# A change to a kernel

A Trainium2 kernel in raw Bass. Each change is traced through the code before it is run; then its result is given, and at the end why.

## The kernel

This version passes the check below. Parts that the changes do not touch are left out, as marked.

~~~python
import concourse.bass as bass
from concourse import mybir
from contextlib import ExitStack
P = 128
ALU = mybir.AluOpType
ACT = mybir.ActivationFunctionType
AX = mybir.AxisListType
F32 = mybir.dt.float32
F32R = mybir.dt.float32r
BF16 = mybir.dt.bfloat16
I32 = mybir.dt.int32
U32 = mybir.dt.uint32
U8 = mybir.dt.uint8
RMAX = bass.bass_isa.ReduceOp.max
QUAD = 4
GROUP = 16
# ... lines 17 to 24 left out
def gnn_four_layers_kernel(nc, t, out):
    N, D = t["x"].shape
    E = t["src"].shape[0]
    REL = t["L0_gnn_rel_emb"].shape[0]
    RSHIFT = 19
    RECIP = -(-(1 << RSHIFT) // (-(-N // P)))
    NT = -(-N // P)
# ... lines 32 to 43 left out
    with ExitStack() as ctx:
        def sb(name, shape, dt, c=ctx):
            return c.enter_context(nc.sbuf_tensor(name, shape, dt))
        def sem(name, c=ctx):
            return c.enter_context(nc.semaphore(name))
        def ps(name, shape, c, dt=F32):
            return c.enter_context(nc.psum_tensor(name, shape, dt))
# ... lines 51 to 56 left out
        def equal(v, o, pairs, n, w, at=0):
# ... lines 58 to 64 left out
        def by_sixteens(rows):
            whole = rows // 16 * 16
            return [(0, whole)] + ([(whole, rows)] if rows > whole else [])
        def apart(eng):
            eng.sem_inc(passed, 1)
        iota_f = sb("iota_f", [P, P], F32)
        iota_b = sb("iota_b", [P, 2 * P], BF16)
        ident_f = sb("ident_f", [P, P], F32)
# ... lines 73 to 78 left out
        B = sb("B", [P, NT, P], F32)
        terms_at = nc.sbuf_base
        SUMS_BYTES = -(-NT * XW * 4 // 32) * 32
        ROW = 2 * P + 2
        terms = sb("terms", [P, (SUMS_BYTES + NT * ROW * 4) // 2], BF16)
        X = terms[:, 0:NT * 3 * P].rearrange("p (t s d) -> p t s d", s=3, d=P)
# ... lines 85 to 88 left out
        with ExitStack() as c1:
# ... lines 90 to 92 left out
            earlier = sb("earlier", [P, QUAD, P], F32, c1)
            before = earlier[:, QUAD - 1, :]
            after = sb("after", [P, P], F32, c1)
# ... lines 96 to 99 left out
            own = sb("own", [P, COLS], F32, c1)
            bucket = sb("bucket", [NT, NT], F32, c1)
            key = sb("key", [P, COLS + GROUP], F32, c1)
            rec = early[:, 0:(COLS + GROUP) * REC // 2].bitcast(F32).rearrange("p (c w) -> p c w", w=REC // 4)
            null = sb("null", [P, 8 * GROUP, REC // 4], F32, c1)
            run = sb("run", [NT, 2, 2, NT], F32, c1)
# ... lines 106 to 109 left out
            loads = sem("loads", c1)
            ends = sem("ends", c1)
            pads = sem("pads", c1)
            consts = sem("consts", c1)
# ... lines 114 to 119 stand in the diff
            pdst = sb("pdst", [P, COLS], I32, c0)
            esrc = sb("esrc", [P, COLS], I32, c0)
            edst = sb("edst", [P, COLS], I32, c0)
            ety2 = sb("ety2", [P, COLS], I32, c0)
            ety64 = sb("ety64", [P, COLS], I32, c0)
            ew = sb("ew", [P, COLS], F32, c0)
            with nc.Block() as block:
                full = E // COLS
                rest = E - full * COLS
                def load_edges(eng, tl, name, done):
                    for a, b in by_sixteens(full):
                        eng.dma_start(tl[a:b, :], t[name][a * COLS:b * COLS].rearrange("(p c) -> p c", c=COLS)).then_inc(done, 16)
                    if rest:
                        eng.dma_start(tl[full:full + 1, 0:rest], t[name][full * COLS:E].rearrange("(p c) -> p c", p=1)).then_inc(done, 16)
                LOAD = 16 * (len(by_sixteens(full)) + (1 if rest else 0))
                @block.scalar
                def _(act):
                    act.wait_ge(pads, 5)
                    for tl, name in ((ety2, "edge_type_2"), (ety64, "edge_type_64"), (ew, "edge_weight")):
                        load_edges(act, tl, name, loads)
                @block.sync
                def _(sp):
# ... lines 142 to 147 stand in the diff
                    step = 8 * GROUP
                    n = 0
                    for a in range(0, NREC, step):
# ... lines 151 to 156 stand in the diff
                            base=PAD, channel_multiplier=0).then_inc(pads, 1)
                    gp.iota(edst[:, :].rearrange("p (a b) -> p a b", a=PADS), pattern=[[1, PADS], [0, COLS // PADS]],
                            base=PAD, channel_multiplier=0).then_inc(pads, 1)
                    gp.iota(iota_f[:, :], pattern=[[1, P]], base=0, channel_multiplier=0,
                            allow_small_or_imprecise_dtypes=True).then_inc(consts, 1)
                    gp.iota(iota_b[:, :], pattern=[[1, 2 * P]], base=0, channel_multiplier=0,
                            allow_small_or_imprecise_dtypes=True).then_inc(consts, 1)
                    gp.iota(bucket[:, :], pattern=[[1, NT]], base=0, channel_multiplier=NT,
                            allow_small_or_imprecise_dtypes=True).then_inc(consts, 1)
                    for m, v in ((ident_f, 0.0), (ident_b, 0.0), (earlier.rearrange("p k n -> p (k n)"), 1.0), (after, 1.0)):
                        gp.memset(m[:, :], v).then_inc(pool_step, 1)
                    gp.memset(ones_f[:, :], 1.0).then_inc(consts, 1)
                    gp.memset(zero_b[:, :], 0.0).then_inc(consts, 1)
                    gp.memset(one_b[:, :], 1.0).then_inc(consts, 1)
# ... lines 171 to 176 stand in the diff
                    gp.affine_select(out=before, in_=before, compare_op=ALU.is_gt, fill=0.0,
                                     base=0, pattern=[[-1, P]], channel_multiplier=1).then_inc(consts, 1)
                    gp.affine_select(out=after[:, :], in_=after[:, :], compare_op=ALU.is_gt, fill=0.0,
                                     base=0, pattern=[[1, P]], channel_multiplier=-1).then_inc(consts, 1)
                @block.vector
                def _(v):
                    n = [0]
                    def link(ins):
                        n[0] += 1
                        ins.then_inc(prep, 1)
                        v.wait_ge(prep, n[0])
                    v.memset(ety2[:, :], 0).then_inc(pads, 1)
                    v.memset(ety64[:, :], 0).then_inc(pads, 1)
                    v.memset(ew[:, :], 0.0).then_inc(pads, 1)
                    link(v.memset(null[:, :, :], 0.0))
                    v.memset(null_h[:, :, H_DL:H_DL + 2], -1.0).then_inc(null_ok, 1)
                    v.memset(null_h[:, :, H_SL:H_SL + 2], -1.0).then_inc(null_ok, 1)
                    for a in (td_b, ts64_b, key):
                        link(v.memset(a[:, COLS:COLS + GROUP], 0.0))
                    for a in (ts_p, td_p):
                        link(v.memset(a[:, COLS:COLS + GROUP, :], 0.0))
                    link(v.memset(rec[:, COLS:COLS + GROUP, :], 0.0))
                    v.wait_ge(ends, 2 * LOAD)
                    def place_and_tile(p, e):
                        link(v.tensor_scalar(p[:, :], e[:, :], float(RECIP), None, ALU.mult))
                        link(v.tensor_scalar(p[:, :], p[:, :], RSHIFT, None, ALU.logical_shift_right))
                        link(v.scalar_tensor_tensor(out=e[:, :], in0=p[:, :], scalar=-float(NT), in1=e[:, :], op0=ALU.mult, op1=ALU.add))
                    place_and_tile(psrc, esrc)
                    link(v.tensor_copy(ts_p[:, 0:COLS, :], twice(esrc[:, :], COLS)))
                    place_and_tile(pdst, edst)
                    link(v.tensor_copy(td_p[:, 0:COLS, :], twice(edst[:, :], COLS)))
                    v.wait_ge(consts, 12)
            with ExitStack() as c2:
                pH = ps("pH", [NT, 512], c2)
                pB = ps("pB", [P, 512], c2)
# ... lines 212 to 215 left out
                incl = sb("incl", [NT, NT], F32, c2)
                hot = sem("hot", c2)
                filled = sem("filled", c2)
# ... lines 219 to 224 stand in the diff
                    def _(v):
                        def onehots(g_first, par):
                            cols = bass.ds(g_first, GROUP)
# ... lines 228 to 234 left out
                        v.tensor_scalar(rec_8[:, 0:COLS, B_REL], ety64[:, :], 0.0, float(REL - 1), ALU.max, ALU.min)
                        v.wait_ge(filled, 3)
                        v.tensor_tensor(key[:, 0:COLS], key[:, 0:COLS], edst[:, :], ALU.add)
                        v.scalar_tensor_tensor(out=own[:, :], in0=edst[:, :], scalar=float(P), in1=own[:, :], op0=ALU.mult, op1=ALU.add)
                        v.wait_ge(counted, 2 * HN + 3)
                        n = [0]
                        def link(ins):
                            n[0] += 1
                            ins.then_inc(ostep, 1)
                            v.wait_ge(ostep, n[0])
# ... lines 245 to 248 left out
                        link(v.tensor_tensor(cnt[:, :], incl[:, :], cnt[:, :], ALU.subtract))
                        link(v.tensor_tensor(cnt[:, :], cnt[:, :], bucket[:, :], ALU.subtract))
                        v.wait_ge(tri_done, 2)
                        link(v.tensor_scalar(cnt[:, :], cnt[:, :], pB[0:NT, 0:1], float(BUCKETS - 1), ALU.add, ALU.add))
                        link(v.tensor_scalar(run[:, :, 1, :], cnt[:, :].unsqueeze(1).broadcast_to([NT, 2, NT]),
                                             float(P), None, ALU.mult))
                        link(v.tensor_copy(n_over[:, :], pB[0:1, 8:9]))
                    @block.scalar
                    def _(act):
                        act.activation(key[:, 0:COLS], esrc[:, :], ACT.Copy, scale=64.0).then_inc(filled, 1)
                        act.activation(own[:, :], esrc[:, :], ACT.Copy, scale=float(NT * P)).then_inc(filled, 1)
                        act.activation(ts64_b[:, 0:COLS], esrc[:, :], ACT.Copy, scale=64.0).then_inc(filled, 1)
                        act.activation(td_b[:, 0:COLS], edst[:, :], ACT.Copy)
                        act.activation(rec_h[:, 0:COLS, H_SL:H_SL + 2], twice(psrc[:, :], COLS), ACT.Copy)
# ... lines 263 to 273 stand in the diff
                                for k in range(GROUP):
                                    mm = pe.matmul(pH[:, 0:NT], hts[:, par, k, 0:NT], htd[:, par, k, 0:NT], start=False, stop=False, skip_group_check=True)
                                mm.then_inc(counted, 1)
                        pe.matmul(pH[:, 0:NT], zero_b[:, 0:NT], zero_b[:, 0:NT], start=False, stop=True, skip_group_check=True).then_inc(counted, 1)
                        pe.wait_ge(ostep, 5)
                        pe.matmul(pB[0:NT, 0:1], after[0:NT, 0:NT], incl[:, NT - 1:NT], start=True, stop=True).then_inc(tri_done, 1)
                        pe.matmul(pB[0:1, 8:9], incl[:, NT - 1:NT], ones_f[0:NT, 0:1], start=True, stop=True).then_inc(tri_done, 1)
            c0.close()
            with ExitStack() as c2:
# ... lines 283 to 286 left out
                s_deg = sem("s_deg", c2)
                hT = sb("hT", [NT, 2, QUAD, P], F32, c2)
                junk = sb("junk", [P, 2, QUAD, QUAD * P], F32, c2)
# ... lines 290 to 297 left out
                pK = [ps(f"pK{i}", [P, 512], c2) for i in range(2)]
                pT = [ps(f"pT{i}", [P, 512], c2) for i in range(2)]
                pG = [ps(f"pG{i}", [P, 512], c2) for i in range(2)]
                pR = ps("pR", [P, 512], c2)
                DEPTH = 2
# ... lines 303 to 305 left out
                s_ht = sem("s_ht", c2)
                s_run = sem("s_run", c2)
                s_look = sem("s_look", c2)
                s_rank = sem("s_rank", c2)
                s_base = sem("s_base", c2)
# ... lines 311 to 336 stand in the diff
                        v.sem_inc(s_rank, DEPTH)
                        v.sem_inc(s_base, DEPTH)
                        def hot(g, par):
                            cols = bass.ds(g * GROUP, GROUP)
# ... lines 341 to 344 left out
                        def places(g, par, hf):
                            h = 2 * g + hf
                            mine = slice(hf * HALF, (hf + 1) * HALF)
                            cols = bass.ds(g * GROUP + hf * HALF, HALF)
                            v.wait_ge(s_base, (h + 1) * (HALF // QUAD) + 2)
                            v.tensor_reduce(base[:, mine, :], prod[:, mine, :, :], AX.X, ALU.add).then_inc(s_pos, 1)
# ... lines 351 to 353 left out
                            v.scalar_tensor_tensor(out=far[:, mine], in0=base[:, mine, 0], scalar=float(P), in1=base[:, mine, 1],
                                                   op0=ALU.is_ge, op1=ALU.mult).then_inc(s_pos, 1)
# ... lines 356 to 360 left out
                            v.tensor_scalar(posl[:, mine], pos[:, mine], P - 1, None, ALU.bitwise_and).then_inc(s_pos, 1)
                            v.tensor_scalar(posh[:, mine], pos[:, mine], 7, None, ALU.logical_shift_right).then_inc(s_pos, 1)
                            v.wait_ge(s_pos, h * 8 + 7)
# ... lines 364 to 369 stand in the diff
                                g = 2 * i + par
                                for w in range(GROUP // QUAD):
                                    q = g * (GROUP // QUAD) + w
                                    v.wait_ge(s_turned, q + 1)
                                    for k in range(QUAD):
                                        col = w * QUAD + k
# ... lines 376 to 381 stand in the diff
                                    if w % 2 == 1:
                                        places(g, par, w // 2)
                                    if w == 1:
                                        hot(g + 1, 1 - par)
                        v.wait_ge(s_deg, 1)
                        v.tensor_copy(dego[:, :], pR[0:NT, NTE:NTE + P]).then_inc(s_deg, 1)
                        v.wait_ge(s_deg, 3)
                        v.tensor_scalar(degs[:, :], pG[0][:, 0:NT], 1.0, None, ALU.add).then_inc(s_deg, 1)
                        v.wait_ge(s_deg, 5)
                        v.reciprocal(deg_out[:, :], degs[:, :]).then_inc(s_deg, 1)
                        n = [0]
                        def link(ins):
                            n[0] += 1
                            ins.then_inc(s_link, 1)
# ... lines 396 to 421 stand in the diff
                        pe.matmul(pR[0:NT, 0:2 * P], zero_b[:, 0:NT], iota_b[:, :], start=True, stop=False, skip_group_check=True)
                        def keys_and_turn(q, w, par, g):
                            pe.wait_ge(s_rank, q + 1)
                            for k in range(QUAD):
                                col = g * GROUP + w * QUAD + k
                                for part, st in ((ts64_b, True), (td_b, False)):
                                    pe.matmul(pK[w % 2][:, k * P:(k + 1) * P], part[:, bass.ds(col, 1)].broadcast_to([P, P]), ident_b[:, :], start=st, stop=not st)
                            pe.wait_ge(s_ht, q + 1)
# ... lines 430 to 435 stand in the diff
                            for par in range(2):
                                g = 2 * i + par
                                for w in range(GROUP // QUAD):
                                    q = g * (GROUP // QUAD) + w
                                    pe.wait_ge(s_run, q + 1)
                                    for k in range(QUAD):
                                        pe.matmul(pR[0:NT, 0:NTE + P], hts[:, par, w * QUAD + k, 0:NT], htd[:, par, w * QUAD + k, :], start=False, stop=False, skip_group_check=True)
                                    if w + 1 < GROUP // QUAD:
# ... lines 444 to 446 left out
                                        keys_and_turn(q + 1, 0, 1 - par, g + 1)
                                    pe.wait_ge(s_ht, q + 3)
                                    pe.wait_ge(s_base, q + 1)
# ... lines 450 to 490 stand in the diff
                                for w in range(GROUP // QUAD):
                                    q = g * (GROUP // QUAD) + w
                                    act.wait_ge(s_turned, q + 1)
# ... lines 494 to 525 stand in the diff
                            for k in range(g * HALF, (g + 1) * HALF):
                                gp.indirect_dma_start(rec_d, bass.IndirectOffsetOnAxis(ap=idx[:, k:k + 1], axis=0), rec[:, k, :], None).then_inc(s_sent[g % 2], 16)
                        gp.wait_ge(s_sent[0], 2 * NG2 * 16 * HALF)
                        gp.wait_ge(s_sent[1], 2 * NG2 * 16 * HALF)
# ... lines 530 to 533 left out
        A = sb("A", [P, NT, XW], F32)
# ... lines 535 to 574 left out
        def aggregate_shared(mode, name, acc):
            by_source = mode in ("relation", "typed")
            wide = 2 * P if by_source else P
# ... lines 578 to 580 left out
            with ExitStack() as c:
# ... lines 582 to 597 left out
                with nc.Block() as block:
                    if mode == "relation":
                        @block.sync
                        def _(sp):
                            sp.wait_ge(s_block, 16)
                            sp.dma_start(recs[:, :, :], records[:, 0:RC, :]).then_inc(s_recs, 16)
                        @block.gpsimd
                        def _(gp):
                            gp.memset(acc[:, :, :], 0.0).then_inc(s_clear, 1)
                    @block.vector
                    def _(v):
                        v.sem_inc(s_acc, 2 * PAIR)
# ... lines 610 to 612 left out
                        def codes(o):
# ... lines 614 to 620 left out
                            if mode == "typed":
                                v.scalar_tensor_tensor(out=over_rel[:, :, :], in0=twice(over_8[:, :, B_TYPE], NOB), scalar=float(P), in1=osl,
                                                       op0=ALU.mult, op1=ALU.add).then_inc(s_codes, 1)
# ... lines 624 to 648 left out
                        def add(o, j):
                            for par in range(2):
# ... lines 651 to 653 left out
                                for k in range(PAIR):
                                    v.wait_ge(s_acc, (g + 2) * PAIR + k)
                                    dst = acc[:, bass.ds(bs[k], 1), 0:width].rearrange("p a w -> p (a w)")
                                    ins = v.tensor_tensor(dst, dst, pO[par][:, k, 0:width], ALU.add)
                                    if mode == "typed":
# ... lines 659 to 661 left out
                                        ins = v.tensor_tensor(number, number, pC[par][:, k, 0:1], ALU.add)
# ... lines 663 to 687 left out
                    def _(act):
                        act.sem_inc(s_cs, DEPTH)
                        def evacuate(g, par):
                            act.wait_ge(s_c, g + 3)
                            act.wait_ge(s_o, g + 1)
                            act.activation(Cs[:, par, :, :], pC[par][:, :, :], ACT.Copy).then_inc(s_cs, 1)
                        act.dma_start(over[:, :, :], records[:, BUCKETS:BUCKETS + NOB, :]).then_inc(s_block, 16)
                        count = act.value_load(n_over[0:1, 0:1], min_val=0, max_val=NOV)
                        def block_of_chunks(o):
                            if not isinstance(o, int):
                                act.wait_ge(s_acc, 2 * PAIR + o * NOB)
                                act.dma_start(over[:, :, :], records[:, bass.ds(o * NOB + BUCKETS, NOB), :]).then_inc(s_block, 16)
# ... lines 700 to 715 left out
                    def _(pe):
                        pe.sem_inc(s_c, DEPTH)
                        pe.sem_inc(s_o, DEPTH)
                        def table(g, par):
# ... lines 720 to 723 left out
                            for k in range(PAIR):
                                if by_source:
                                    mm = pe.matmul(pC[par][:, k, 0:P], h1[:, par, k, 0:P], h2[:, par, k, :], start=True, stop=True)
                                    if mode == "relation":
                                        mm = pe.matmul(pC[par][:, k, P:2 * P], h3[:, par, k, :], h2[:, par, k, :], start=True, stop=True)
                                    else:
                                        mm = pe.matmul(pC[par][:, k, P:2 * P], h1[:, par, k, P:2 * P], h2[:, par, k, :], start=True, stop=True)
                                else:
                                    mm = pe.matmul(pC[par][:, k, :], h2[:, par, k, :], h1[:, par, k, :], start=True, stop=True)
                            mm.then_inc(s_c, 1)
                        count = pe.value_load(n_over[0:1, 0:1], min_val=0, max_val=NOV)
                        def block_of_chunks(o):
                            pe.wait_ge(s_codes, o * CONV + CONV)
                            apart(pe)
                            with pe.Fori(0, NJ) as j:
                                i = o * NJ + j
                                with pe.If(i * (2 * PAIR) < count):
                                    table(2 * i, 0)
                                    table(2 * i + 1, 1)
                                    for par in range(2):
# ... lines 744 to 747 left out
                                        for k in range(PAIR):
# ... lines 749 to 751 left out
                                            if mode == "weighted":
                                                mm = pe.matmul(o_k, Cs[:, par, k, :], A[:, bass.ds(As[k], 1), :].rearrange("p a w -> p (a w)"), start=True, stop=True)
                                            elif mode == "typed":
                                                for h in range(2):
                                                    for s in range(2):
                                                        mm = pe.matmul(pO[par][:, k, h * P:(h + 1) * P], Cs[:, par, k, h * P:(h + 1) * P],
                                                                       Xr[:, bass.ds(As[k], 1), s * P:(s + 1) * P].rearrange("p a w -> p (a w)"), start=(s == 0), stop=(s == 1))
                                                mm = pe.matmul(pC[par][:, k, 0:2], Cs[:, par, k, P:2 * P], Xr[:, 0, 2 * P:ROW], start=True, stop=True)
                                            elif mode == "plain":
                                                for s in range(2):
                                                    mm = pe.matmul(o_k, Cs[:, par, k, 0:P], Xr[:, bass.ds(As[k], 1), s * P:(s + 1) * P].rearrange("p a w -> p (a w)"),
                                                                   start=(s == 0), stop=(s == 1))
                                            else:
                                                for s in range(3):
                                                    mm = pe.matmul(o_k, Cs[:, par, k, 0:P], X[:, bass.ds(As[k], 1), s, :].rearrange("p a w -> p (a w)"),
                                                                   start=(s == 0), stop=(s == 2 and not by_source))
                                                if mode == "relation":
                                                    for s in range(3):
                                                        mm = pe.matmul(o_k, Cs[:, par, k, P:2 * P], relx[:, s, :], start=False, stop=(s == 2))
# ... lines 771 to 777 left out
        def aggregate_own(mode, name, acc, k):
# ... lines 779 to 784 left out
            NHB = 4 if mode == "relation" else 2
            AHEAD = 3 if mode == "relation" else 2
            nW, nB, nV = len(WEIGHTS[k]), len(BIASES[k]), len(VECTORS[k])
            with ExitStack() as c:
# ... lines 789 to 819 left out
                WT = sb(f"nWT{name}", [P, nW, P], F32, c) if nW else None
# ... lines 821 to 830 left out
                xT = sb(f"nxT{name}", [P, QUAD, P], F32, c) if nW else None
                wnat = xT[:, 0:nW, :] if nW else None
# ... lines 833 to 856 left out
                SUMS = len(pO)
# ... lines 858 to 860 left out
                s_load = sem(f"n_load{name}", c) if k < 4 else None
# ... lines 862 to 871 left out
                s_bare, s_term, s_wt = [sem(f"{n}{name}", c) if k == 2 else None for n in ("t_bare", "t_term", "t_wt")]
# ... lines 873 to 895 left out
                with nc.Block() as block:
                    @block.sync
                    def _(sp):
# ... lines 899 to 920 left out
                        if k == 4:
                            last = P - 1
# ... lines 923 to 935 left out
                    if k in (1, 2):
                        @block.gpsimd
                        def _(gp):
                            if mode == "weighted":
                                for i in range(NT):
                                    w = recs[:, i * NT:(i + 1) * NT, F_W]
                                    if i >= 2:
                                        gp.wait_ge(s_hot, (i - 1) * NQ)
                                    gp.tensor_copy(wt[:, i % 2, :, 0, :], twice(w, NT)).then_inc(s_term, 1)
                                    gp.wait_ge(s_term, 3 * i + 1)
                                    if i >= 1:
                                        gp.wait_ge(s_wt, i)
                                    gp.tensor_tensor(wrest, w, wt[:, i % 2, :, 0, 0], ALU.subtract).then_inc(s_term, 1)
                                    gp.wait_ge(s_term, 3 * i + 2)
                                    gp.tensor_copy(wt[:, i % 2, :, 1, :], twice(wrest, NT)).then_inc(s_term, 1)
                                    gp.wait_ge(s_term, 3 * i + 3)
                                    gp.tensor_tensor(wt[:, i % 2, :, 2, :], twice(wrest, NT), wt[:, i % 2, :, 1, :], ALU.subtract).then_inc(s_wt, 1)
                            gp.wait_ge(s_o, NT * U + PRE)
                            gp.memset(A1 if k == 1 else A[:, :, :], 0.0).then_inc(s_wiped, 1)
                            if k == 2:
                                gp.wait_ge(s_step, (NB - 1) * STEPS[k] + 3)
                                gp.memset(A1, 0.0).then_inc(s_wiped, 1)
                            gp.wait_ge(s_wiped, 1 if k == 1 else 3)
                    @block.vector
                    def _(v):
# ... lines 961 to 969 left out
                        def make(i, q):
# ... lines 971 to 980 left out
                            if mode == "weighted":
# ... lines 982 to 987 left out
                                ins = v.tensor_tensor(h1[:, par, 0:n, :, :].rearrange("p n s (a b) -> p n s a b", b=2),
# ... lines 989 to 1012 left out
                        def take(i):
# ... lines 1014 to 1017 left out
                            else:
# ... lines 1019 to 1028 left out
                                ins = v.tensor_tensor(dst, dst, total[:, 0, :], ALU.add)
                                if mode == "typed":
                                    ins = v.tensor_tensor(A1[:, i, 0:P], A1[:, i, 0:P], total[:, 1, :], ALU.add)
# ... lines 1032 to 1073 left out
                        def node(m, tl, q):
# ... lines 1075 to 1209 left out
                            if k == 3:
# ... lines 1211 to 1218 left out
                                if at == (0, 5):
                                    after()
                                    for j in range(G7):
                                        ins = v.scalar_tensor_tensor(out=sqr[:, j, :], in0=vec[:, 1, :], scalar=A1[:, m * G7 + j, P:P + 1], in1=sqr[:, j, :],
# ... lines 1223 to 1304 left out
                    def _(act):
# ... lines 1306 to 1396 left out
                        def batch(o, m):
                            for tl in range(G7):
                                i = o * G7 + tl
                                for u in range(U):
                                    n = cut[u + 1] - cut[u]
                                    if mode == "typed":
                                        G = i * U + u
# ... lines 1404 to 1445 left out
                    def _(pe):
                        pe.sem_inc(s_c, PRE)
                        pe.sem_inc(s_o, PRE)
                        def table(i, u):
                            G = i * U + u
# ... lines 1451 to 1453 left out
                            for j in range(cut[q + 1] - cut[q]):
                                if mode == "weighted":
                                    for s in range(3):
                                        mm = pe.matmul(pC[u % 2][:, j, :], bare[G % 3][:, j, 0, :], h1[:, q % NHB, j, s, :], start=s == 0, stop=s == 2)
# ... lines 1458 to 1460 left out
                                mm = pe.matmul(pC[u % 2][:, j, :], lhsT, rhs, start=True, stop=True)
# ... lines 1462 to 1598 left out
                    def _(v):
                        v.tensor_reduce(gm[:, 0, :], q.rearrange("p t h -> p h t"), AX.X, ALU.max).then_inc(s_gm, 1)
                        v.wait_ge(s_gp, 1)
                        v.tensor_tensor(q, q, gm[:, 1, :].unsqueeze(1).broadcast_to([P, NT, HEADS]), ALU.subtract).then_inc(s_e, 1)
                        v.wait_ge(s_ex, 1)
                        h = A[:, :, 0:P].rearrange("p t (h d) -> p t h d", h=HEADS)
                        v.tensor_tensor(h, h, q.unsqueeze(3).broadcast_to([P, NT, HEADS, DV]), ALU.mult).then_inc(s_e, 1)
                    @block.gpsimd
                    def _(gp):
                        gp.wait_ge(s_gm, 1)
                        gp.partition_all_reduce(gm[:, 1, :], gm[:, 0, :], P, RMAX).then_inc(s_gp, 1)
                    @block.scalar
                    def _(act):
                        act.wait_ge(s_e, 1)
                        act.activation(q, q, ACT.Exp).then_inc(s_ex, 1)
# ... lines 1614 to 1619 left out
                    def _(v):
                        v.tensor_scalar(high[:, :, :].bitcast(I32), A[:, T, 0:P].bitcast(I32), -(1 << 12), None, ALU.bitwise_and).then_inc(s_r, 1)
                        v.wait_ge(s_r, NB)
                        v.tensor_tensor(Xr[:, T, P:2 * P], A[:, T, 0:P], high[:, :, :], ALU.subtract).then_inc(s_x1, 1)
                    @block.scalar
                    def _(act):
                        act.wait_ge(s_r, NB)
                        act.activation(Xr[:, T, 0:P], high[:, :, :], ACT.Copy).then_inc(s_x0, 1)
# ... lines 1628 to 1657 left out
~~~

## The check

Each version is built for the chip and then run in the instruction-level simulator with its race detector on. The run must end, and the outputs must be finite and agree with the reference within bounds. A version can fail by a data race, a semaphore race, a deadlock, NaN or inf, wrong values, a read of memory that it has not written, or a refusal by the build. The simulator fills memory that was never written with NaN and refuses most reads of bytes that still belong to an earlier tile.

## Change 1, to the kernel above

~~~diff
--- before.py
+++ after.py
@@ -114,6 +114,13 @@
             pool_step = sem("pool_step", c1)
             prep = sem("prep", c1)
             null_ok = sem("null_ok", c1)
+            WT = sb("WT0", [P, 2, P], F32, c1)
+            wnat = sb("wnat0", [P, 3, P], F32, c1)
+            relT = sb("relT0", [P, REL], F32, c1)
+            bias = sb("bias0", [P, 2, P], F32, c1)
+            s_pad = sem("s_pad0", c1)
+            s_load = sem("s_load0", c1)
+            s_xin = sem("s_xin0", c1)
             nulled = sem("nulled", c1)
             c0 = ExitStack()
             psrc = sb("psrc", [P, COLS], I32, c0)
@@ -142,6 +149,11 @@
                     sp.wait_ge(pads, 5)
                     for tl, name in ((esrc, "src"), (edst, "dst")):
                         load_edges(sp, tl, name, ends)
+                    for j, w in enumerate(("L0_gnn_W_msg", "L0_gnn_W_self")):
+                        sp.dma_start(wnat[:, j, :], t[w]).then_inc(s_load, 16)
+                    sp.dma_start(wnat[0:REL, 2, :], t["L0_gnn_rel_emb"]).then_inc(s_load, 16)
+                    for j, w in enumerate(("L0_gnn_b_msg", "L0_gnn_b_self")):
+                        sp.dma_start(bias[:, j, :], t[w].rearrange("(a n) -> a n", a=1).broadcast_to([P, P])).then_inc(s_load, 16)
                     sp.wait_ge(null_ok, 2)
                     r = rec_d.rearrange("(p c) w -> p (c w)", p=P)
                     W = REC // 4
@@ -151,6 +163,12 @@
                         b = min(a + step, NREC)
                         sp.dma_start(r[:, a * W:b * W], null[:, 0:b - a, :].rearrange("p c w -> p (c w)")).then_inc(nulled, 16)
                         n += 16
+                    last = P - 1
+                    assert 0 < N - last * NT < NT
+                    sp.wait_ge(s_pad, 1)
+                    for a, b in by_sixteens(last):
+                        sp.dma_start(B[a:b, :, :], t["x"][a * NT:b * NT, :].rearrange("(p t) d -> p t d", t=NT)).then_inc(s_xin, 16)
+                    sp.dma_start(B[last:P, 0:N - last * NT, :], t["x"][last * NT:N, :].rearrange("(p t) d -> p t d", p=P - last)).then_inc(s_xin, 16)
                 @block.gpsimd
                 def _(gp):
                     gp.iota(esrc[:, :].rearrange("p (a b) -> p a b", b=PADS), pattern=[[0, COLS // PADS], [1, PADS]],
@@ -171,6 +189,9 @@
                     gp.memset(eps[:, 0:1], 1e-5).then_inc(consts, 1)
                     gp.memset(eps[:, 1:2], 1e-9).then_inc(consts, 1)
                     gp.wait_ge(pool_step, 4)
+                    gp.wait_ge(consts, 8)
+                    gp.memset(B[96:P, N - (P - 1) * NT:NT, :], 0.0).then_inc(s_pad, 1)
+                    gp.wait_ge(s_pad, 1)
                     for m in (ident_f, ident_b):
                         gp.affine_select(out=m[:, :], in_=m[:, :], compare_op=ALU.not_equal, fill=1.0,
                                          base=0, pattern=[[-1, P]], channel_multiplier=1).then_inc(consts, 1)
@@ -219,6 +240,8 @@
                 counted = sem("counted", c2)
                 ostep = sem("ostep", c2)
                 tri_done = sem("tri_done", c2)
+                pW = ps("pW", [P, 512], c2)
+                w_turned = sem("w_turned", c2)
                 HN = COLS // (2 * GROUP)
                 with nc.Block() as block:
                     @block.vector
@@ -263,11 +286,18 @@
                         act.activation(rec_h[:, 0:COLS, H_DL:H_DL + 2], twice(pdst[:, :], COLS), ACT.Copy)
                         act.activation(rec_8[:, 0:COLS, B_TS], esrc[:, :], ACT.Copy)
                         act.activation(rec_8[:, 0:COLS, B_TD], edst[:, :], ACT.Copy)
+                        act.wait_ge(w_turned, 3)
+                        act.activation(WT[:, :, :].rearrange("p w n -> p (w n)"), pW[:, 0:2 * P], ACT.Copy)
+                        act.activation(relT[:, :], pW[:, 2 * P:2 * P + REL], ACT.Copy)
                         act.wait_ge(loads, 3 * LOAD)
                         act.activation(rec[:, 0:COLS, F_W], ew[:, :], ACT.Copy)
                     @block.tensor
                     def _(pe):
                         pe.matmul(pH[:, 0:NT], zero_b[:, 0:NT], zero_b[:, 0:NT], start=True, stop=False, skip_group_check=True).then_inc(counted, 2)
+                        pe.wait_ge(s_load, 16 * 5)
+                        for w in range(2):
+                            pe.transpose(pW[:, w * P:(w + 1) * P], wnat[:, w, :], ident_f[:, :]).then_inc(w_turned, 1)
+                        pe.transpose(pW[:, 2 * P:2 * P + REL], wnat[0:REL, 2, :], ident_f[0:REL, 0:REL]).then_inc(w_turned, 1)
                         with pe.Fori(0, HN) as i:
                             for par in range(2):
                                 pe.wait_ge(hot, 2 * i + par + 1)
@@ -311,26 +341,23 @@
                 s_pos = sem("s_pos", c2)
                 s_idx = sem("s_idx", c2)
                 s_sent = [sem(f"s_sent{i}", c2) for i in range(2)]
-                WT = sb("WT0", [P, 2, P], F32, c2)
-                wnat = sb("wnat0", [P, 3, P], F32, c2)
-                relT = sb("relT0", [P, REL], F32, c2)
                 rel_r = sb("rel_r0", [REL, P], F32, c2)
-                bias = sb("bias0", [P, 2, P], F32, c2)
-                xT = sb("xT0", [P, 2, QUAD, P], F32, c2)
-                msg = junk[:, 0, 0, :].rearrange("p (n d) -> p n d", d=P)
-                s_pad = sem("s_pad0", c2)
-                s_load = sem("s_load0", c2)
+                xs = sb("xs0", [P, P], F32, c2)
+                s_xs = sem("s_xs0", c2)
+                xT = sb("xT0", [P, P], F32, c2)
+                msg = sb("msg0", [P, P], F32, c2)
+                pL = ps("pL", [P, 3, P], c2)
                 s_wt = sem("s_wt0", c2)
-                s_wc = sem("s_wc0", c2)
                 s_link = sem("s_link0", c2)
                 s_tp = sem("s_tp0", c2)
                 s_xt = sem("s_xt0", c2)
                 s_y = sem("s_y0", c2)
-                s_done = sem("s_done0", c2)
+                s_lin = sem("s_lin0", c2)
                 QUADS = COLS // QUAD
-                PARTS = [(a, min(a + QUAD, NT)) for a in range(0, NT, QUAD)]
-                LOADS0 = 16 * (6 + len(by_sixteens(P - 1)))
                 NG2 = COLS // (2 * GROUP)
+                assert NG2 == NT
+                LIN = 7
+                XIN = 16 * (1 + len(by_sixteens(P - 1)))
                 with nc.Block() as block:
                     @block.vector
                     def _(v):
@@ -364,6 +391,29 @@
                             v.scalar_tensor_tensor(out=idx[:, cols], in0=posl[:, mine], scalar=float(NREC), in1=posh[:, mine],
                                                    op0=ALU.mult, op1=ALU.add).then_inc(s_idx, 1)
                             v.sem_inc(s_pos, 1)
+                        def linear(i, slot):
+                            def term(s):
+                                return X[:, bass.ds(i, 1), s, :].rearrange("p a d -> p (a d)")
+                            def done(n):
+                                v.wait_ge(s_lin, i * LIN + n + 1)
+                            own_x = B[:, bass.ds(i, 1), :].rearrange("p a d -> p (a d)")
+                            if slot == 4:
+                                v.wait_ge(s_y, i + 1)
+                                v.tensor_tensor(msg[:, :], pL[:, 1, :], bias[:, 0, :], ALU.add).then_inc(s_lin, 1)
+                                v.tensor_tensor(own_x, own_x, pL[:, 2, :], ALU.add).then_inc(s_lin, 1)
+                            if slot == 5:
+                                done(2)
+                                v.tensor_scalar(term(0), msg[:, :], 1.0, None, ALU.mult).then_inc(s_lin, 1)
+                            if slot == 6:
+                                done(3)
+                                v.tensor_tensor(msg[:, :], msg[:, :], term(0), ALU.subtract).then_inc(s_lin, 1)
+                                v.tensor_tensor(own_x, own_x, bias[:, 1, :], ALU.add).then_inc(s_lin, 1)
+                                done(5)
+                                v.tensor_scalar(term(1), msg[:, :], 1.0, None, ALU.mult).then_inc(s_lin, 1)
+                            if slot == 7:
+                                done(6)
+                                v.tensor_tensor(term(2), msg[:, :], term(1), ALU.subtract).then_inc(s_lin, 1)
+                        v.sem_inc(s_lin, 1)
                         hot(0, 0)
                         with v.Fori(0, NG2) as i:
                             for par in range(2):
@@ -376,6 +426,7 @@
                                         ins = v.scalar_tensor_tensor(out=junk[:, w % 2, k, 0:(k + 1) * P], in0=pK[w % 2][:, 0:(k + 1) * P], scalar=key[:, bass.ds(g * GROUP + col, 1)],
                                                                      in1=earlier[:, QUAD - 1 - k:QUAD, :].rearrange("p k n -> p (k n)"), op0=ALU.is_equal, op1=ALU.mult, accum_out=rank[:, par, col:col + 1])
                                     ins.then_inc(s_rank, 1)
+                                    linear(i, par * (GROUP // QUAD) + w)
                                     v.wait_ge(s_look, q + 3)
                                     v.tensor_tensor(prod[:, w * QUAD:(w + 1) * QUAD, :, :], pG[w % 2][:, 0:QUAD * 2 * NT].rearrange("p (k a b) -> p k a b", k=QUAD, a=2),
                                                     htd[:, par, w * QUAD:(w + 1) * QUAD, 0:NT].unsqueeze(2).broadcast_to([P, QUAD, 2, NT]), ALU.mult).then_inc(s_base, 1)
@@ -396,26 +447,12 @@
                             v.wait_ge(s_link, n[0])
                         link(v.memset(relx[:, :, :], 0.0))
                         v.memset(relw[:, P:P + 1], 1.0)
-                        v.wait_ge(s_wt, 4)
+                        v.wait_ge(s_wt, 1)
                         link(v.tensor_copy(relw[:, 0:P], pK[1][0:REL, 0:P]))
                         link(v.tensor_copy(relx[0:REL, 0, :], pK[1][0:REL, 0:P]))
                         link(v.tensor_tensor(rel_r[:, :], pK[1][0:REL, 0:P], relx[0:REL, 0, :], ALU.subtract))
                         link(v.tensor_copy(relx[0:REL, 1, :], rel_r[:, :]))
                         link(v.tensor_tensor(relx[0:REL, 2, :], rel_r[:, :], relx[0:REL, 1, :], ALU.subtract))
-                        for j, (a, b) in enumerate(PARTS):
-                            y = msg[:, 0:b - a, :]
-                            Y = [p[j % 2][:, 0:(b - a) * P].rearrange("p (n d) -> p n d", d=P) for p in (pT, pG)]
-                            x = B[:, a:b, :]
-                            wide = [bias[:, w, :].unsqueeze(1).broadcast_to([P, b - a, P]) for w in range(2)]
-                            v.wait_ge(s_y, j + 1)
-                            link(v.tensor_tensor(y, Y[0], wide[0], ALU.add))
-                            link(v.tensor_scalar(X[:, a:b, 0, :], y, 1.0, None, ALU.mult))
-                            link(v.tensor_tensor(y, y, X[:, a:b, 0, :], ALU.subtract))
-                            link(v.tensor_scalar(X[:, a:b, 1, :], y, 1.0, None, ALU.mult))
-                            link(v.tensor_tensor(X[:, a:b, 2, :], y, X[:, a:b, 1, :], ALU.subtract))
-                            link(v.tensor_tensor(x, x, Y[1], ALU.add))
-                            link(v.tensor_tensor(x, x, wide[1], ALU.add))
-                            v.sem_inc(s_done, 1)
                     @block.tensor
                     def _(pe):
                         pe.sem_inc(s_look, DEPTH)
@@ -430,6 +467,16 @@
                             for k in range(QUAD):
                                 mm = pe.matmul(pT[w % 2][0:NT, k * P:(k + 1) * P], hts[:, par, w * QUAD + k, 0:NT], ident_b[:, :], start=True, stop=True)
                             mm.then_inc(s_turned, 1)
+                        def turn_x(i):
+                            pe.wait_ge(s_lin, i * LIN + 1)
+                            pe.wait_ge(s_xs, i + 1)
+                            pe.transpose(pL[:, 0, :], xs[:, :], ident_f[:, :]).then_inc(s_tp, 1)
+                        def project_x(i):
+                            pe.wait_ge(s_xt, i + 1)
+                            for w in range(2):
+                                mm = pe.matmul(pL[:, 1 + w, :], xT[:, :], WT[:, w, :], start=True, stop=True)
+                            mm.then_inc(s_y, 1)
+                        pe.sem_inc(s_tp, 1)
                         pe.wait_ge(s_hot, 1)
                         keys_and_turn(0, 0, 0, 0)
                         with pe.Fori(0, NG2) as i:
@@ -450,41 +497,20 @@
                                     for k in range(QUAD):
                                         mm = pe.matmul(pG[w % 2][:, k * 2 * NT:(k + 1) * 2 * NT], hT[:, w % 2, k, :], run[:, w % 2, :, :].rearrange("p a b -> p (a b)"), start=True, stop=True)
                                     mm.then_inc(s_look, 1)
+                                    if (par, w) == (0, 1):
+                                        turn_x(i)
+                                    if (par, w) == (0, 3):
+                                        project_x(i)
                         pe.matmul(pR[0:NT, 0:2 * P], zero_b[:, 0:NT], iota_b[:, :], start=False, stop=True, skip_group_check=True).then_inc(s_deg, 1)
                         pe.wait_ge(s_deg, 2)
                         pe.wait_ge(s_base, QUADS + DEPTH)
                         pe.transpose(pG[0][:, 0:NT], dego[:, :], ident_f[0:NT, 0:NT]).then_inc(s_deg, 1)
-                        pe.wait_ge(s_load, LOADS0)
                         pe.wait_ge(s_rank, QUADS + DEPTH)
-                        for w in range(2):
-                            pe.transpose(pK[0][:, w * P:(w + 1) * P], wnat[:, w, :], ident_f[:, :]).then_inc(s_wt, 1)
-                        pe.transpose(pK[0][:, 2 * P:2 * P + REL], wnat[0:REL, 2, :], ident_f[0:REL, 0:REL]).then_inc(s_wt, 1)
-                        pe.wait_ge(s_wc, 2)
                         pe.matmul(pK[1][0:REL, 0:P], relT[:, :], WT[:, 0, :], start=True, stop=True).then_inc(s_wt, 1)
-                        pe.wait_ge(s_link, 6)
-                        pe.wait_ge(s_deg, 6)
-                        pe.wait_ge(s_ht, QUADS + DEPTH)
-                        def turn_x(j):
-                            a, b = PARTS[j]
-                            if j >= 2:
-                                pe.wait_ge(s_xt, j - 1)
-                            for k in range(b - a):
-                                mm = pe.transpose(pK[j % 2][:, k * P:(k + 1) * P], B[:, a + k, :], ident_f[:, :])
-                            mm.then_inc(s_tp, 1)
-                        turn_x(0)
-                        for j, (a, b) in enumerate(PARTS):
-                            if j + 1 < len(PARTS):
-                                turn_x(j + 1)
-                            pe.wait_ge(s_xt, j + 1)
-                            if j >= 2:
-                                pe.wait_ge(s_done, j - 1)
-                            for w, p in enumerate((pT, pG)):
-                                for k in range(b - a):
-                                    mm = pe.matmul(p[j % 2][:, k * P:(k + 1) * P], xT[:, j % 2, k, :], WT[:, w, :], start=True, stop=True)
-                            mm.then_inc(s_y, 1)
                     @block.scalar
                     def _(act):
                         act.sem_inc(s_ht, DEPTH)
+                        act.wait_ge(s_xin, XIN)
                         with act.Fori(0, NG2) as i:
                             for par in range(2):
                                 g = 2 * i + par
@@ -494,32 +520,17 @@
                                     act.wait_ge(s_look, q + 1)
                                     act.activation(run[:, w % 2, 0, :], pR[0:NT, 0:NT], ACT.Copy).then_inc(s_run, 1)
                                     act.activation(hT[:, w % 2, :, :].rearrange("p k n -> p (k n)"), pT[w % 2][0:NT, 0:QUAD * P], ACT.Copy).then_inc(s_ht, 1)
+                                    if (par, w) == (0, 0):
+                                        act.wait_ge(s_tp, i + 1)
+                                        act.wait_ge(s_lin, i * LIN + 1)
+                                        act.activation(xs[:, :], B[:, bass.ds(i, 1), :].rearrange("p a d -> p (a d)"), ACT.Copy).then_inc(s_xs, 1)
+                                    if (par, w) == (0, 2):
+                                        act.wait_ge(s_tp, i + 2)
+                                        act.activation(xT[:, :], pL[:, 0, :], ACT.Copy).then_inc(s_xt, 1)
                         act.wait_ge(s_deg, 4)
                         act.activation(degs[:, :], degs[:, :], ACT.Sqrt).then_inc(s_deg, 1)
-                        act.wait_ge(s_wt, 3)
-                        act.activation(WT[:, :, :].rearrange("p w n -> p (w n)"), pK[0][:, 0:2 * P], ACT.Copy).then_inc(s_wc, 1)
-                        act.activation(relT[:, :], pK[0][:, 2 * P:2 * P + REL], ACT.Copy).then_inc(s_wc, 1)
-                        for j, (a, b) in enumerate(PARTS):
-                            act.wait_ge(s_tp, j + 1)
-                            if j >= 2:
-                                act.wait_ge(s_y, j - 1)
-                            act.activation(xT[:, j % 2, 0:b - a, :].rearrange("p n d -> p (n d)"), pK[j % 2][:, 0:(b - a) * P], ACT.Copy).then_inc(s_xt, 1)
-                    @block.sync
-                    def _(sp):
-                        for j, w in enumerate(("L0_gnn_W_msg", "L0_gnn_W_self")):
-                            sp.dma_start(wnat[:, j, :], t[w]).then_inc(s_load, 16)
-                        sp.dma_start(wnat[0:REL, 2, :], t["L0_gnn_rel_emb"]).then_inc(s_load, 16)
-                        for j, w in enumerate(("L0_gnn_b_msg", "L0_gnn_b_self")):
-                            sp.dma_start(bias[:, j, :], t[w].rearrange("(a n) -> a n", a=1).broadcast_to([P, P])).then_inc(s_load, 16)
-                        last = P - 1
-                        assert 0 < N - last * NT < NT
-                        sp.wait_ge(s_pad, 1)
-                        for a, b in by_sixteens(last):
-                            sp.dma_start(B[a:b, :, :], t["x"][a * NT:b * NT, :].rearrange("(p t) d -> p t d", t=NT)).then_inc(s_load, 16)
-                        sp.dma_start(B[last:P, 0:N - last * NT, :], t["x"][last * NT:N, :].rearrange("(p t) d -> p t d", p=P - last)).then_inc(s_load, 16)
                     @block.gpsimd
                     def _(gp):
-                        gp.memset(B[96:P, N - (P - 1) * NT:NT, :], 0.0).then_inc(s_pad, 1)
                         gp.wait_ge(nulled, 16 * -(-NREC // (8 * GROUP)))
                         for g in range(4 * NG2):
                             gp.wait_ge(s_idx, g + 1)
~~~

### Trace

1. The hunks in order.
- H1: `WT`, `wnat`, `relT`, `bias`, `s_pad`, `s_load` move into `c1`; `s_xin` is new.
- H2: SP loads five weight and bias arrays in block 1 on `s_load`.
- H3: SP loads `x` into `B` on `s_xin` after `s_pad`.
- H4: GpSimd clears the tail of `B` in block 1.
- H5: PSUM `pW`, semaphore `w_turned` in block 2.
- H6: PE transposes into `pW`; ScalarE copies to `WT`, `relT`.
- H7: `xs`, `xT`, `msg`, PSUM `pL`, `s_xs`, `s_lin`, `LIN`, `XIN`, `assert NG2 == NT`.
- H8, H9: `linear(i, slot)` in the VectorE loop, seed on `s_lin`.
- H10: `s_wt` wait 4 becomes 1; the `PARTS` loop goes.
- H11, H12: `turn_x`, `project_x` in the PE loop, seed on `s_tp`; old PE tail goes.
- H13, H14: ScalarE waits `s_xin`, fills `xs`, `xT`; old ScalarE tail, SP section and memset go.

2. H4, can `gp.wait_ge(consts, 8)` be met? Increments before it: `iota_f`, `iota_b`, `bucket` (3), `ones_f`, `zero_b`, `one_b` (6), two `eps` (8). All are GpSimd's own and earlier. The four `affine_select` increments come after `gp.wait_ge(s_pad, 1)` and bring the total to 12, the value VectorE waits for. Exactly one set of increments meets each wait.

3. H2, H3, load counts. `s_load`: 2+1+2 DMAs, 80, and PE waits `16 * 5`. `by_sixteens(127)` gives (0,112), (112,127), so three DMAs, 48 = `XIN`. The Trainium skill, "DMA: Bandwidth & Descriptors", warns that a shared semaphore proves landing only at the full count; both waits are full counts. The memset and the loads overlap on `B[96:127]`, ordered by `sp.wait_ge(s_pad, 1)`. Row 127 gets its head from the DMA and its tail from the memset, so `B` is fully written. VectorE reads `bias` in block 3, behind PE's wait for 80 in block 2 and the block end.

4. H5, H6. `pW` is a 512-column tensor, a bank apart from the open `pH` group, so the transposes clear no bits of `pH`. ScalarE reads columns 0:256+REL after `act.wait_ge(w_turned, 3)`, each increment sitting on a transpose. `WT` and `relT` are read by PE only in block 3; they rely on the block end, as do the neighbouring copies into `td_b` and `rec_h`. PE's wait depends on block-1 DMAs alone, so no cycle forms.

5. H7, space. Printed PSUM in block 3: `pK` 2, `pT` 2, `pG` 2, `pR` 1, and `pL` at 3·128·4 = 1536 bytes, the eighth bank. Lines 283-305 are partly left out. In SBUF, about 3.5 KiB plus 4·REL bytes now live beside `c0`; block 3 swaps 4096 bytes of `xT` for 1536. The total cannot be formed. The sizes behind `NG2 == NT` are left out as well.

6. H8, `s_lin` by hand. Seed 1. Trip 0: slot 4 gives 2, 3; `done(2)` waits 3; term 0 gives 4; `done(3)` waits 4; slot 6 gives 5, 6; `done(5)` waits 6; term 1 gives 7; `done(6)` waits 7; term 2 gives 8 = `1 * LIN + 1`. Trip 10 starts at 71, waits 73, 74, 76, 77, ends at 78. The last trip ends at 7·NT+1. Every wait equals all increments issued so far, so each same-engine read of `msg`, `own_x` or a term follows a completed write. The arithmetic is the old sequence per tile: `msg` = projection + bias 0, three terms, `B` += projection + bias 1.

7. Can two engines meet in the `pL` bank? The Trainium skill, "PSUM — Partial Sum Buffer", forbids this even on disjoint columns. Trip i: transpose after `s_lin >= 7i+1` and `s_xs >= i+1`; ScalarE reads after `s_tp >= i+2` (seed plus i+1 transposes); `project_x` writes after `s_xt >= i+1`; VectorE reads after `s_y >= i+1`, raised by the second matmul, and that page says matmul writes land in issue order; the next transpose waits `7(i+1)+1`. The chain is serial on trips 0, 10 and NT−1 alike. Each slot-4 instruction has one PSUM input, which is legal.

8. SBUF reuse. `xs` is rewritten after `act.wait_ge(s_tp, i + 1)`, the transpose of trip i−1. `xT` is rewritten after `s_tp >= i+2`, whose transpose waited for `s_lin`, itself behind `s_y >= i`. `msg` in trip i+1 is written behind `s_y >= i+2`, behind `turn_x`'s wait for term 2 of trip i. `B[i]` is read by ScalarE after `s_xin >= 48`, then written by VectorE behind `s_xs`, `s_tp`, `s_xt`, `s_y`. All four are ordered by printed waits.

9. Is there a cycle? Let q = 8i + slot; look(q) needs hT(q) and prod(q−2).
- ScalarE at q = 8i waits for VectorE's slot 7 of trip i−1. That comes after rank(8i−1) and needs look(8i−2), thus hT(8i−2), already issued. At i = 0 the seeds meet both waits.
- `turn_x` follows look(8i+1) and needs `xs` from ScalarE step 8i, which precedes hT(8i+1).
- ScalarE at 8i+2 needs that transpose; look(8i+1) needs only prod(8i−1).
- `project_x` follows look(8i+3); `xT` was issued before hT(8i+3).
- VectorE at 8i+4 waits `s_y`; look(8i+3) needs prod(8i+1), earlier in its stream.
Every new wait points backwards. The waits inside `hot` and `places` are partly left out.

10. Removed blocks. Gone are `s_wc`, `s_done`, `s_load` in block 3, and PE's waits on `s_link` 6, `s_deg` 6 and `s_ht`. The last three guarded reuse of `pK`, `pG`, `pT` by the deleted matmuls. The remaining write to `pK[1]` keeps `pe.wait_ge(s_rank, QUADS + DEPTH)`; it is the only `s_wt` increment, matching `v.wait_ge(s_wt, 1)`. Nothing still printed waits on a removed increment.

11. Earlier writes to `X`. Terms are now written during the loop while `rec` and the code arrays are live. Where `early`, `ts_p`, `td_p`, `td_b`, `ts64_b` lie is left out. The printed old VectorE tail wrote all of `X` with no wait on `s_sent`, which speaks against `rec` overlapping `X`. No printed line shows any overlap.

12. Weighing. No printed line yields a fault. What remains rests on unseen lines: SBUF room beside `c0` or the assert, which would refuse the build first, and an overlap with `X`, which would race. The riskiest new access is the transpose into `pL[:, 0, :]` while VectorE may still read the same bank; `pe.wait_ge(s_lin, i * LIN + 1)` closes it. The version is expected to pass.

Verdict before the run: it passes the check (chance of passing: 72 in 100).

### Result

The version passed the check. It also gave the right result on a Trainium2 chip.

## Why change 1 passed

A near version failed with a data race:

~~~text
RaceCondition: Serialization hazard (Pool instruction with Q7 core 6 writing SBUF partitions 96-111 then Pool instruction with Q7 core 0 writing SBUF partitions 96-111): the earlier instruction is Pool instruction #19 and engine Pool is only synchronized with Pool instructions through #4 when the current instruction issues; two Q7 cores both reading, or both writing, the same 16 SBUF partitions at the same time can corrupt data and hang the Pool engine (seen on trn2 hardware). Make the Pool engine wait for the earlier instruction's completion before it issues the current one.
Earlier instruction:
[cut]
~~~

From that version to this one:

~~~diff
--- before.py
+++ after.py
@@ -189,7 +189,8 @@
                     gp.memset(eps[:, 0:1], 1e-5).then_inc(consts, 1)
                     gp.memset(eps[:, 1:2], 1e-9).then_inc(consts, 1)
+                    gp.wait_ge(pool_step, 4)
+                    gp.wait_ge(consts, 8)
                     gp.memset(B[96:P, N - (P - 1) * NT:NT, :], 0.0).then_inc(s_pad, 1)
                     gp.wait_ge(s_pad, 1)
-                    gp.wait_ge(pool_step, 4)
                     for m in (ident_f, ident_b):
                         gp.affine_select(out=m[:, :], in_=m[:, :], compare_op=ALU.not_equal, fill=1.0,
~~~

The weak place is the moved `gp.memset(B[96:P, N - (P - 1) * NT:NT, :], 0.0)`. It starts at partition 96 and now sits among GpSimd instructions that cover 128 partitions. In the old kernel it was the first instruction of its GpSimd section, likely protected by the block boundary.

The deciding rule comes from the message: two Q7 cores must not both write the same 16 partitions at once, and the pair was core 6, then core 0, on partitions 96-111. The near version issued this memset with no wait before it in its block, it is the only GpSimd instruction printed there that starts at partition 96, and the repair only puts waits before it, so it is the core 0 writer. Pool instruction #19 is likely one of the preceding full-partition iotas or memsets; the message is cut there.

Here `gp.wait_ge(pool_step, 4)` covers four memsets, and `gp.wait_ge(consts, 8)` covers three iotas and five memsets, ending with the last `eps` one. `gp.wait_ge(s_pad, 1)`, in both versions, holds back the `affine_select` calls.

The Trainium skill, "GPSIMD Engine Reference", says consecutive Pool instructions are no barrier between cores. No chip run of the near version is shown.

The trace in hindsight. The forecast was right but missed the risk the near run exposes. Step 2 recounts correctly (8, then 12), yet asked only whether `gp.wait_ge(consts, 8)` can be met, not what it guards. Step 12 ranked `pL` riskiest instead. Steps 6 to 9 carried the forecast; their semaphore counts hold.

Step 9 is false in "look(8i+1) needs only prod(8i−1)": it also needs hT(8i+1) through `pe.wait_ge(s_ht, q + 3)` and the `run` copy through `pe.wait_ge(s_run, q + 1)`. Both come earlier on ScalarE, so no cycle follows. Step 1 misnumbers the hunks: the diff has 13, so there is no H14, and `act.wait_ge(s_xin, XIN)` stands in H12.

Steps 4, 5, 9 and 11 rested on left-out lines or the block end. The result settles space, `NG2 == NT` and the feared overlap with `X`.

To carry over. When a GpSimd instruction that starts at a partition other than 0, here 96, is moved among full-partition GpSimd instructions, check that the engine waits for completion both before and after it, even where the tensors differ.
